# A change to a kernel

A Trainium2 kernel in raw Bass. Each change is traced through the code before it is run; then its result is given, and at the end why.

## The kernel

This version passes the check below. Parts that the changes do not touch are left out, as marked.

~~~python
from contextlib import ExitStack
import numpy as np
import concourse.bass as bass
from concourse import mybir
ALU = mybir.AluOpType
ACT = mybir.ActivationFunctionType
F32 = mybir.dt.float32
BF16 = mybir.dt.bfloat16
F16 = mybir.dt.float16
I32 = mybir.dt.int32
U16 = mybir.dt.uint16
ONLY_DVE = (mybir.EngineType.DVE,)
ONLY_PE = (mybir.EngineType.PE,)
P = 128
BANK = 512
# ... lines 16 to 24 left out
        self.staged = sem("sort_staged")
# ... lines 26 to 31 left out
        self.tr, self.trc, self.hmm, self.relu = sem("self_tr"), sem("self_trc"), sem("self_hmm"), sem("self_relu")
        self.var, self.std, self.ch = sem("self_var"), sem("self_std"), sem("self_ch")
        self.done, self.stored = sem("self_done"), sem("self_stored")
# ... lines 35 to 37 left out
        self.lo, self.lo0 = lo, lo0
        self.oht, self.smm, self.staged = sem("z_oht"), sem("z_smm"), sem("z_staged")
        self.chunk = [sem(f"z_chunk{k}") for k in range(5)]
        self.payload = sem("z_payload")
# ... lines 42 to 46 left out
        self.pst = own["pst"]
        self.oh = own["oh"]
        self.mm = own["mm"]
# ... lines 50 to 53 left out
        self.lo, self.lo0 = lo, lo0
        self.attr = attr
        self.oht = own["oht"]
        self.tr = own["tr"]
        self.trc = own["trc"]
        self.hmm = own["hmm"]
# ... lines 60 to 67 left out
        self.lo, self.lo0 = lo, lo0
        self.oht = own["oht"]
# ... lines 70 to 76 left out
        self.tr, self.trc, self.hmm, self.relu = sem("n0_tr"), sem("n0_trc"), sem("n0_hmm"), sem("n0_relu")
        self.var_a, self.std_a, self.rdy, self.nrm = sem("n0_var_a"), sem("n0_std_a"), sem("n0_rdy"), sem("n0_nrm")
        self.var_b, self.std_b, self.xnew = sem("n0_var_b"), sem("n0_std_b"), sem("n0_xnew")
        self.ptr, self.ptrc, self.pmm, self.pev = sem("n0_ptr"), sem("n0_ptrc"), sem("n0_pmm"), sem("n0_pev")
        self.ch = sem("n0_ch")
class NodeSems:
    def __init__(self, own, nth, steps):
        self.own, self.done, self.half = own, nth * steps, nth * (steps // 2) * 16
        self.var, self.std, self.ch, self.xnew = own["var"], own["std"], own["ch"], own["xnew"]
        self.xl, self.st, self.tab = ([own[f"{what}{k}"] for k in range(2)] for what in ("xl", "st", "tab"))
        self.ptr, self.ptrc, self.pmm, self.pev = own["ptr"], own["ptrc"], own["pmm"], own["pev"]
        self.tr, self.one = own["tr"], own["one"]
# ... lines 89 to 93 left out
        self.ch = sem("gin_ch")
# ... lines 95 to 98 left out
        self.mm = sem("gin_mm")
# ... lines 100 to 103 left out
        self.zev = sem("gin_zev")
        self.tab = sem("gin_tab")
def wait(eng, sem, value):
    if not isinstance(value, int) or value > 0:
        eng.wait_ge(sem, value)
class Chain:
    def __init__(self, eng, sem):
        self.eng, self.sem, self.base, self.n = eng, sem, 0, 0
    def begin(self, base):
        self.base, self.n = base, 0
    def post(self, ins):
        self.n += 1
        ins.then_inc(self.sem, 1)
# ... lines 117 to 121 left out
def gnn_program(nc, t, out):
    x, src, dst = t["x"], t["src"], t["dst"]
    edge_attr, edge_weight = t["edge_attr_128"], t["edge_weight"]
    N, D = x.shape
    E = src.shape[0]
    H = t["L1_gnn_W1_0"].shape[1]
    NB = -(-N // P)
    NP = NB * P
    EC = E // P
    ETAIL = E - EC * P
    COLS = EC + 1
    SG = 10
    SGROUPS = EC // SG
    assert SGROUPS * SG == EC and SGROUPS % 2 == 0 and ETAIL > 0
    G = 4
    RING = 8
    BODY = G * RING
    TILES = -(-((E + NB * (P - 1)) // P) // BODY) * BODY
# ... lines 140 to 146 stand in the diff
    ACCW = 132
    BSTEP = 7
    NSTEPS = NB // BSTEP
    assert NSTEPS * BSTEP == NB and NSTEPS % 2 == 0
    NCH = 25
    CH = N // NCH
    assert CH * NCH == N and CH <= BANK
# ... lines 154 to 158 left out
    with ctx:
        def sb(name, shape, dt=F32):
            return ctx.enter_context(nc.sbuf_tensor(name, shape, dt))
        def sem(name):
            return ctx.enter_context(nc.semaphore(name))
        def dram(name, shape, dt=F32):
            return nc.dram_tensor(name, shape, dt, kind="Internal").ap()
        pre_tab = dram("pre_tab", (NP, D))
# ... lines 167 to 177 stand in the diff
        work = sb("work", [P, 14720])
        pay_a = sb("pay_a", [P, TILES, FA])
        blk_a = sb("blk_a", [1, TILES], I32)
        def carver(region, start):
            at = [start]
            def take(shape, dt=F32):
                n = int(np.prod(shape))
                words = n if dt in (F32, I32) else n // 2
                v = region[:, at[0]:at[0] + words]
                at[0] += words
                assert at[0] <= region.shape[1], (at[0], region.shape)
                if dt is not F32:
                    v = v.bitcast(dt)
                if len(shape) == 2:
                    v = v.rearrange("p (a b) -> p a b", a=shape[0])
                elif len(shape) == 3:
                    v = v.rearrange("p (a b c) -> p a b c", a=shape[0], b=shape[1])
                return v
            return take
        acc = big[:, 0:NB * ACCW]
        side = big[:, NB * ACCW:2 * NB * ACCW]
        p_all = side[:, 0:NP]
        z_all = side[:, 0:NB * H]
        h_all = side[0:H, 0:NP]
# ... lines 202 to 207 stand in the diff
        before_h = sb("before_h", [P, P], BF16)
        onecol = sb("onecol", [P, 2 * P], BF16)
        ws_t = sb("ws_t", [P, D])
        wn_t = sb("wn_t", [P, D])
        bias0 = sb("bias0", [P, 2 * D], BF16)
        ones_h = sb("ones_h", [P, P], BF16)
        scale0 = sb("scale0", [P, 2 * D])
# ... lines 215 to 220 left out
        b2c = sb("b2c", [1, D])
        gamma2 = sb("gamma2", [P, D])
        beta2 = sb("beta2", [P, D])
        kaug = sb("kaug", [P, HROW])
        ka = sb("ka", [P, 2])
        a_all = sb("a_all", [P, NB])
        small = sb("small", [P, 16])
# ... lines 228 to 233 stand in the diff
        key_i = [take((COLS,), I32), take((COLS,), I32)]
        wt = take((COLS,))
        lo_a = take((COLS,), I32)
        pos_a = key_i[0]
        raw = take((4, P))
        raw_offs = take((2 * D,))
# ... lines 240 to 247 stand in the diff
        pos_f = take((COLS,))
        base = take((COLS,))
        eq = take((2, COLS + 1), BF16)
        cmp_a = eq.rearrange("p a c -> p (a c)")[:, 0:TILES]
        hi_h = take((COLS + 1,), BF16)[:, 0:COLS]
        tile_no = take((TILES,))
        base_lo = scan_a[0].bitcast(F16)[:, 0:COLS]
# ... lines 255 to 257 left out
        take = carver(side, 4 * COLS + 1024)
# ... lines 259 to 265 left out
        take = carver(side, 0)
        eq_b = take((2, TILES), BF16)
        cmp_b = eq_b[:, 0, :]
        blk_f = eq_b.rearrange("p a c -> p (a c)").bitcast(F32)[0:1, 0:TILES]
        hi_b = take((TILES,), BF16)
# ... lines 271 to 276 stand in the diff
        baseb_i = base_b.bitcast(I32)
        baseb_lo = scan_b[0].bitcast(F16)[:, 0:TILES]
        baseb_hi = scan_b[1].bitcast(BF16)[:, 0:TILES]
        hib_i = scan_b[0].bitcast(I32)
# ... lines 281 to 294 stand in the diff
        onehot = take((4, G, P))
        lo_bc = take((4, G * P))
        onehot_t = take((2, G * P))
        score = take((2, 4, G))
        attr = take((4, G, D))
# ... lines 300 to 307 stand in the diff
        blk_b = take((TILES,), I32)[0:1, :]
        pay_a_i = pay_a.bitcast(I32)
        take = carver(work, 0)
        xin = take((2, BSTEP, D))
        xnew = take((2, BSTEP, D))
        tabrow = take((2, BSTEP * HROW))
# ... lines 314 to 316 left out
        take = carver(work, 0)
# ... lines 318 to 325 left out
        take = carver(work, 0)
        bn_part = take((NCH, 6))
        bn_cols = take((8,))
        s_ident, s_onecol, s_before, s_fillsrc, s_init = (sem(n) for n in
            ("s_ident", "s_onecol", "s_before", "s_fillsrc", "s_init"))
        s_keyin, s_win, s_fill = (sem(n) for n in ("s_keyin", "s_win", "s_fill"))
# ... lines 332 to 337 stand in the diff
        s_pay = [sem(f"s_pay{k}") for k in range(3)]
        s_lot, s_lotc, s_lost, s_blkf, s_blkmm, s_pb = (sem(n) for n in
            ("s_lot", "s_lotc", "s_lost", "s_blkf", "s_blkmm", "s_pb"))
# ... lines 341 to 343 left out
        simple = {k: sem(f"sum_{k}") for k in ("zero", "pst", "oh", "mm", "acc")}
# ... lines 345 to 347 left out
        p0 = PassSems(0, 0, simple, got, 0)
        z1 = MessageSems(sem, got, per_pass, lo_in, 0)
        s1 = PassSems(0, GROUPS, simple, got, 0)
        p2 = PassSems(0, 2 * GROUPS, simple, got, 2 * per_pass)
        p3 = MlpSems({k: sem(f"p3_{k}") for k in names + ("tr", "trc", "hmm", "var", "std", "hch", "hid", "msg")},
                     got, 3 * per_pass, lo_in, per_lo, attr_in_sems)
        p4 = AttentionSems({k: sem(f"p4_{k}") for k in names + ("smm", "sc", "exp")},
                           got, 4 * per_pass, lo_in, 2 * per_lo)
        n0 = FirstNodeSems(sem)
# ... lines 357 to 359 left out
        gin = GinSems(sem)
# ... lines 361 to 363 left out
        ps_flat = ps[:, :, :].rearrange("p a b -> p (a b)")
        PAY = (0, 64, 448, TILES)
        ATTR_TOTAL = SGROUPS // 2 * 16 * SG
        HIST, SCAN, PLACE = 56, 152, 176
# ... lines 368 to 419 left out
        def node_sp(sp, n, table, to, kind):
# ... lines 421 to 430 left out
            def step(s, k, u):
# ... lines 432 to 435 left out
                if live(g, NSTEPS):
# ... lines 437 to 445 left out
                    if kind != 4:
                        sp.wait_ge(n.pev, g + (n.done + 1))
                        if kind == 2:
                            tab, row = q_tab, tabrow[:, kk, 0:BSTEP * D].rearrange("p (b f) -> p b f", f=D)
                        else:
                            tab, row = h_tab, tabrow[:, kk].rearrange("p (b f) -> p b f", f=HROW)
# ... lines 452 to 454 left out
        def _(sp):
# ... lines 456 to 479 left out
            sp.wait_ge(p0.acc, TILES)
# ... lines 481 to 488 left out
            def edge_in(p, attrs):
                def step(s, k, u):
                    if attrs:
                        wait(sp, p.tr, s - 3)
                        sp.dma_start(attr[:, k % 4], edges_a_v[:, bass.ds(s * G, G), 0:D]).then_inc(p.attr[k % 4], 16)
                    wait(sp, p.oht, s - 3)
                    sp.dma_start(lo_bc[:, k % 4, :], lo_rows[bass.ds(s * (G * P), G * P)].partition_broadcast(P)).then_inc(p.lo[k % 4], 16)
                run_steps(sp, GROUPS, RING, 0, step)
            sp.wait_ge(n0.pev, NSTEPS)
# ... lines 498 to 500 left out
            edge_in(z1, False)
            for h in range(RING):
                sp.wait_ge(got[h], 2 * per_pass)
            def chunk_in(s, k, u):
# ... lines 505 to 516 stand in the diff
            node_sp(sp, n3, x2_tab, x3_tab, 3)
            sp.wait_ge(n3.pev, n3.done + NSTEPS)
            for k in range(2):
                sp.wait_ge(n3.tab[k], n3.half + NSTEPS // 2 * 16)
                sp.wait_ge(n3.st[k], n3.half + NSTEPS // 2 * 16)
            edge_in(p4, False)
# ... lines 523 to 526 left out
        def _(pool):
            for k in key_i:
                pool.memset(k[:, EC:COLS], NOKEY)
            pool.memset(wt[:, EC:COLS], 0.0).then_inc(s_init, 1)
# ... lines 531 to 533 left out
            pool.memset(fill_a, 0.0).then_inc(s_fillsrc, 1)
            pool.memset(fill_b, 0.0).then_inc(s_fillsrc, 1)
# ... lines 536 to 545 left out
                               pattern=[[1, P]], channel_multiplier=-1).then_inc(s_before, 1)
            pool.wait_ge(s_onecol, 1)
# ... lines 548 to 554 stand in the diff
                pool.wait_ge(order.attr[k], s // 2 * 16 + 16)
                pool.wait_ge(order.staged, s * 4 + 4)
                for j in range(SG):
                    pool.indirect_dma_start(out=edges_a, out_offset=bass.IndirectOffsetOnAxis(ap=stage_pos[:, k, j:j + 1], axis=0),
                                            in_=stage_a[:, k, j, :], in_offset=None).then_inc(order.scat[k], 16)
            pool.wait_ge(order.attr[0], 16 * (SGROUPS // 2 + 1))
# ... lines 561 to 567 stand in the diff
                        pool.wait_ge(used, used0 + s - RING + 1)
                    for j in range(G):
# ... lines 570 to 597 stand in the diff
                act.activation(stage_a[rows_of, k, cols, D], lo_a[rows_of, at], ACT.Copy).then_inc(order.staged, 1)
                act.activation(stage_i[rows_of, k, cols, D + 1], key_i[1][rows_of, at], ACT.Copy).then_inc(order.staged, 1)
                act.activation(stage_a[rows_of, k, cols, D + 2], wt[rows_of, at], ACT.Copy).then_inc(order.staged, 1)
                act.activation(stage_pos[rows_of, k, cols], pos_a[rows_of, at], ACT.Copy).then_inc(order.staged, 1)
            act.wait_ge(s_keyin, 96)
            act.wait_ge(ranks.ranked, 1)
            for s in range(SGROUPS):
# ... lines 605 to 613 left out
                if s == 72:
                    act.wait_ge(own.done, NSTEPS)
# ... lines 616 to 618 left out
            for i in range(-1, NSTEPS + 3):
# ... lines 620 to 622 left out
                if 0 <= i + 1 < NSTEPS:
                    act.wait_ge(n0.tr, i + 2)
                    wait(act, n0.hmm, i)
                    act.activation(feat0[:, (i + 1) % 2], bank_slot((i + 1) % 2)[:, 0:BSTEP * D], ACT.Copy).then_inc(n0.trc, 1)
                if 0 <= i < NSTEPS:
                    act.wait_ge(n0.rdy, i + 1)
                    for j in range(BSTEP):
                        ins = act.activation(hid0[:, i % 3, j], hid0[:, i % 3, j], ACT.Identity,
                                             scale=mom_a[i % 2][7][:, j:j + 1], bias=mom_a[i % 2][1][:, j:j + 1])
                    ins.then_inc(n0.nrm, 1)
                if 0 <= i + 1 < NSTEPS:
                    act.wait_ge(n0.hmm, i + 2)
                    wait(act, n0.var_b, i - 1)
                    act.activation(hid0[:, (i + 1) % 3].rearrange("p b f -> p (b f)"), bank_slot((i + 1) % 2)[:, 0:BSTEP * D], ACT.Relu).then_inc(n0.relu, 1)
                if 0 <= i - 2 < NSTEPS:
                    g = i - 2
                    act.wait_ge(n0.ptr, g + 1)
                    act.activation(proj0[:, g % 2], bank_slot(g % 2)[:, 2 * BANK:2 * BANK + BSTEP * D], ACT.Copy).then_inc(n0.ptrc, 1)
                    act.wait_ge(n0.pmm, g + 1)
                    act.activation(z_all[:, g * (BSTEP * H):(g + 1) * (BSTEP * H)], bank_slot(g % 2)[:, 2 * BANK:2 * BANK + BSTEP * H], ACT.Copy).then_inc(n0.pev, 1)
# ... lines 643 to 645 left out
            act.wait_ge(s_pb, 2)
            for k in range(3):
                act.wait_ge(n0.st[k], (NSTEPS - k + 2) // 3 * 16)
# ... lines 649 to 661 stand in the diff
                    act.wait_ge(n.var, s + (n.done + 1))
                    act.activation(mom[6], mom[5], ACT.Sqrt).then_inc(n.std, 1)
                def evacuate(g, kk, gu):
                    act.wait_ge(n.ptr, g + (n.done + 1))
                    act.activation(proj_t[:, kk], bank_slot(kk)[:, 0:BSTEP * D], ACT.Copy).then_inc(n.ptrc, 1)
                    wait(act, n.tab[kk], gu * 16 + n.half)
                    act.wait_ge(n.pmm, g + (n.done + 1))
                    res = bank_slot(kk)[:, 0:BSTEP * 2 * D].rearrange("p (b f) -> p b f", f=2 * D)
                    if kind == 2:
                        act.activation(p_all[:, bass.ds(g * (BSTEP * D), BSTEP * D)].rearrange("p (b f) -> p b f", f=D), res[:, :, 0:D], ACT.Copy)
                        act.activation(tabrow[:, kk, 0:BSTEP * D].rearrange("p (b f) -> p b f", f=D), res[:, :, D:2 * D], ACT.Copy).then_inc(n.pev, 1)
                    else:
# ... lines 674 to 676 left out
                        act.activation(a_all[:, bass.ds(g * BSTEP, BSTEP)], res[:, :, D + 1:D + 2].rearrange("p b o -> p (b o)"), ACT.Copy).then_inc(n.pev, 1)
# ... lines 678 to 689 left out
            def gin_act(l):
                g = gin
                act.wait_ge(p2.mm, (l + 2) * GROUPS)
                act.activation(acc[:, UCUT:NB * H], ps_flat[:, UCUT:NB * H], ACT.Copy).then_inc(g.u, 1)
# ... lines 694 to 722 left out
            def mlp(s, k, u):
# ... lines 724 to 737 left out
                if live(g, GROUPS):
                    act.wait_ge(p.hid, g + 1)
                    wait(act, p.mm, g - 1)
                    for j in range(G):
                        ins = act.activation(msg[:, kk % 2, j], hid[:, kk % 2, j], ACT.Relu, scale=spread[:, kk, 2, j:j + 1])
# ... lines 743 to 753 left out
        def _(pe):
# ... lines 755 to 821 left out
            def group(s):
                sum_step(s, s % RING, s // RING)
# ... lines 824 to 872 left out
            END = PLACE + 2 * NB
# ... lines 874 to 885 left out
            pe.wait_ge(s_pb, 2)
            pe.wait_ge(p0.acc, TILES)
            for i in range(-1, NSTEPS + 2):
# ... lines 889 to 896 left out
                if 0 <= g < NSTEPS:
                    turned = bank_slot(g % 2)[:, 2 * BANK:4 * BANK]
                    pe.wait_ge(n0.xnew, g + 1)
                    wait(pe, n0.pev, g - 1)
# ... lines 901 to 903 left out
                if s < NSTEPS:
# ... lines 905 to 908 left out
                    m.then_inc(n0.hmm, 1)
                if 0 <= g < NSTEPS:
                    pe.wait_ge(n0.ptrc, g + 1)
                    for j in range(BSTEP):
                        m = pe.matmul(turned[:, j * H:(j + 1) * H], lhsT=proj0[:, g % 2, j * D:(j + 1) * D], rhs=w1[0][:, :], start=True, stop=True)
                    m.then_inc(n0.pmm, 1)
            pe.wait_ge(n0.pev, NSTEPS)
            def z_of(s, k, u):
                bl = load_blocks(ONLY_PE, blk_a, s)
                pe.wait_ge(z1.oht, s + 1)
# ... lines 919 to 926 stand in the diff
                for at in range(0, NB * H, BANK):
                    w = min(BANK, NB * H - at)
                    pe.matmul(ps_flat[:, at:at + w], lhsT=ident[:, :], rhs=z_all[:, at:at + w], start=True, stop=True, skip_group_check=True)
            def chunk_sum(s, k, u):
                bl = load_blocks(ONLY_PE, blk_b, s)
# ... lines 932 to 939 stand in the diff
                if live(g, GROUPS):
                    bl = load_blocks(ONLY_PE, blk_b, g)
                    pe.wait_ge(p2.oh, g + (2 * GROUPS + 1))
# ... lines 943 to 951 stand in the diff
                    g, (kk, gu) = s - 1, back(k, u, 1, 2)
                    front = bank_slot(k)
                    if live(s, NSTEPS) and kind == 2:
                        wait(pe, n.pev, s + (n.done - 1))
                        for j in range(BSTEP):
                            m = pe.transpose(front[:, j * D:(j + 1) * D], y_all[:, bass.ds(s * (BSTEP * P) + j * P, P)], ident[:, :])
                        m.then_inc(n.tr, 1)
                    if live(g, NSTEPS):
                        pe.wait_ge(n.xnew, g + (n.done + 1))
                        if kind == 3:
                            wait(pe, n.pev, g + (n.done - 1))
# ... lines 963 to 965 left out
                    if live(g, NSTEPS):
                        pe.wait_ge(n.ptrc, g + (n.done + 1))
# ... lines 968 to 1016 left out
            def mlp(s, k, u):
# ... lines 1018 to 1024 left out
                if live(g, GROUPS):
                    bl = load_blocks(ONLY_PE, blk_a, g)
# ... lines 1027 to 1051 left out
            def attend(s, k, u):
                g, (kk, gu) = s - 1, back(k, u, 1, RING)
                if live(g, GROUPS):
                    bl = load_blocks(ONLY_PE, blk_a, g)
# ... lines 1056 to 1061 left out
                if live(g, GROUPS):
# ... lines 1063 to 1068 left out
                    m.then_inc(q.mm, 1)
            run_steps(pe, GROUPS, RING, 4, attend)
        @block.vector
        def _(dve):
# ... lines 1073 to 1091 left out
            ch(dve.tensor_copy(kaug[:, D:D + 2], ps[:, 3, 0:2]))
            ch(dve.memset(pos_f, 0.0))
            ch(dve.memset(small[:, :], 0.0))
            assert ch.n == PREP, ch.n
            dve.wait_ge(s_keyin, 96)
            ch = Chain(dve, s_sort)
# ... lines 1098 to 1103 stand in the diff
            def hist(s, k, u):
                wait(dve, o.hist, s - 1)
                dve.tensor_scalar(eq[:, k, 0:COLS], hi_h, iota[:, bass.ds(s, 1)], None, ALU.is_equal).then_inc(o.eqh, 1)
            run_steps(dve, NB, 2, 0, hist)
            dve.wait_ge(o.hist, NB)
            counts = bank_slot(0)[:, 0:COLS]
            ch.post(dve.tensor_copy(base, counts))
# ... lines 1111 to 1177 left out
            dve.scalar_tensor_tensor(out=bias0[:, :], in0=bias_part[2], scalar=bias_sel[:, 2:3], in1=bias_part[0], op0=ALU.mult, op1=ALU.add).then_inc(own.bias, 1)
            for s in range(NSTEPS):
# ... lines 1180 to 1183 left out
                dve.wait_ge(own.hmm, s + 1)
                dve.tensor_scalar(self_hid.rearrange("p b f -> p (b f)"), front, 0.0, None, ALU.max).then_inc(own.relu, 1)
                dve.wait_ge(own.relu, s + 1)
                for j in range(BSTEP):
                    ins = dve.bn_stats(self_stats[:, j, :], self_hid[:, j])
# ... lines 1189 to 1192 left out
                for j in range(BSTEP):
                    ins = dve.tensor_scalar(self_hid[:, j], self_hid[:, j], self_mom[4][:, j:j + 1], self_mom[7][:, j:j + 1], ALU.subtract, ALU.mult)
# ... lines 1195 to 1198 left out
                dve.tensor_tensor(part, part, self_hid, ALU.add).then_inc(own.done, 1)
                dve.wait_ge(own.done, s + 1)
            dve.wait_ge(own.stored, 16)
            dve.memset(acc[:, 0:NP], 0.0).then_inc(p0.zero, 1)
            dve.wait_ge(p0.zero, 1)
            AHEAD = 2
            def stage_edges(p, s, k):
                dve.tensor_copy(pst[:, k], pay_a[:, bass.ds(s * G, G), :]).then_inc(p.pst, 1)
            def weighted_onehot(p, k, j, scale):
                ins = dve.tensor_scalar(onehot[:, k % 4, j], iota[:, :], pst[:, k, j, 0:1], scale, ALU.is_equal, ALU.mult)
                if j == G - 1:
                    ins.then_inc(p.oh, 1)
            def add_tile(p, bl, g, j, pitch, width, tile_sums):
# ... lines 1212 to 1218 stand in the diff
                dve.memset(acc[:, 0:words], 0.0).then_inc(p.zero, 1)
                dve.wait_ge(p.zero, 1)
            def sum_step(s, k, u):
                if live(s, GROUPS):
                    stage_edges(p0, s, k)
                    dve.wait_ge(p0.pst, s + 1)
# ... lines 1225 to 1227 left out
                if live(g, GROUPS):
                    bl = load_blocks(ONLY_DVE, blk_a, g)
                    dve.wait_ge(p0.mm, g + 1)
                    for j in range(G):
                        add_tile(p0, bl, g, j, D, D, ps[:, kk, j * D:(j + 1) * D])
            def group(s):
                sum_step(s, s % RING, s // RING)
            def hist_b(r, k):
                dve.wait_ge(o.hist, r + (NB - 1))
                dve.tensor_scalar(eq_b[:, k, :], hi_b, iota[:, bass.ds(r, 1)], None, ALU.is_equal).then_inc(o.eqh, 1)
            def place_b(r, k):
                dve.wait_ge(o.took, r * 2 + (NB - 2))
                dve.tensor_copy(block_row_b[:, k, :], ident[:, bass.ds(r, 1)].to_broadcast([P, P]))
                dve.tensor_scalar(eq_b[:, k, :], hi_b, iota[:, bass.ds(r, 1)], None, ALU.is_equal).then_inc(o.eqp, 1)
            def take_b(q, k, h):
                dve.wait_ge(o.pos, q + (NB + 1))
                dve.wait_ge(o.took, q + NB)
                dve.sem_inc(begun, 1)
                cols = slice(2 * BANK * h, min(TILES, 2 * BANK * (h + 1)))
                dve.copy_predicated(posb_f[:, cols], eq_b[:, k, cols].bitcast(U16), ps_flat[:, 4 * BANK + cols.start:4 * BANK + cols.stop]).then_inc(o.took, 1)
# ... lines 1248 to 1325 left out
            END = PLACE + 2 * NB
# ... lines 1327 to 1339 left out
            group(END + 4)
            dve.scalar_tensor_tensor(out=pos_b, in0=pos_b, scalar=float(2 * TILES), in1=hib_i, op0=ALU.mult, op1=ALU.add).then_inc(s_pb, 1)
            group(END + 5)
            ch.post(dve.tensor_scalar(lo_tmp_b, pay_a_i[:, :, 1], P - 1, None, ALU.bitwise_and))
            group(END + 6)
            dve.tensor_copy(blk_f, blk_a[0:1, :]).then_inc(s_blkf, 1)
# ... lines 1346 to 1357 stand in the diff
            for s in range(GROUPS, GROUPS + 2):
                group(s)
            dve.wait_ge(p0.acc, TILES)
            dve.wait_ge(s_pb, 2)
            c = Chain(dve, n0.ch)
            c.begin(0)
            for i in range(NSTEPS + 2):
                if i < NSTEPS:
                    m = mom_a[i % 2]
                    dve.wait_ge(n0.relu, i + 1)
                    for j in range(BSTEP):
                        ins = dve.bn_stats(stats0[0][:, j, :], hid0[:, i % 3, j])
# ... lines 1370 to 1372 left out
                if g >= 0:
# ... lines 1374 to 1376 left out
                    for j in range(BSTEP):
                        xn = xn0[:, g % 3, j]
                        ins = dve.tensor_scalar(xn, xn, mb[4][:, j:j + 1], mb[7][:, j:j + 1], ALU.subtract, ALU.mult)
                    ins.then_inc(n0.xnew, 1)
                if i < NSTEPS:
                    dve.wait_ge(n0.std_a, i + 1)
                    c(dve.reciprocal(m[7], m[6]))
                    dve.scalar_tensor_tensor(out=m[1], in0=m[4], scalar=-1.0, in1=m[7], op0=ALU.mult, op1=ALU.mult).then_inc(n0.rdy, 1)
                g = i - 1
                if 0 <= g < NSTEPS:
# ... lines 1387 to 1393 left out
                    for j in range(BSTEP):
                        ins = dve.bn_stats(stats0[1][:, j, :], xn0[:, g % 3, j])
# ... lines 1396 to 1398 left out
            def node_dve(n, kind):
                c = Chain(dve, n.ch)
                def step(s, k, u):
# ... lines 1402 to 1404 left out
                    if kind != 4:
                        wait(dve, n.ptr, s + (n.done - 1))
# ... lines 1407 to 1420 left out
                    for j in range(BSTEP):
                        ins = dve.bn_stats(stats[:, j, :], xn[:, j])
                    c(ins)
                    mean_var(c, stats, mom, 1e-5).then_inc(n.var, 1)
                    dve.wait_ge(n.std, s + (n.done + 1))
                    c(dve.reciprocal(mom[7], mom[6]))
                    for j in range(BSTEP):
                        ins = dve.tensor_scalar(xn[:, j], xn[:, j], mom[4][:, j:j + 1], mom[7][:, j:j + 1], ALU.subtract, ALU.mult)
                    ins.then_inc(n.xnew, 1)
                    assert c.n == COUNT, (kind, c.n, COUNT)
                COUNT = {2: 9, 3: 9, 4: 12}[kind]
                CHAIN0 = {2: 0, 3: 9 * NSTEPS, 4: 18 * NSTEPS}[kind]
                if kind == 3:
# ... lines 1434 to 1454 stand in the diff
                g = gin
                c = Chain(dve, g.ch)
                c.begin(l * GIN_CHAIN)
                dve.wait_ge(p2.mm, (l + 2) * GROUPS)
                dve.tensor_copy(acc[:, 0:4 * BANK], ps_flat[:, 0:4 * BANK]).then_inc(g.u, 1)
                def affine(part, done, cols, gain, shift):
                    c(dve.bn_aggr(cols[:, 0:2], part))
                    dve.tensor_scalar(cols[:, 2:3], cols[:, 1:2], 1e-5, None, ALU.add).then_inc(g.var, 1)
                    dve.wait_ge(g.std, 2 * l + done)
# ... lines 1464 to 1466 left out
                    dve.tensor_tensor(cols[:, 6:7], shift, cols[:, 7:8], ALU.subtract).then_inc(g.aff, 1)
                for n in range(NCH):
                    dve.wait_ge(g.relu, l * NSTEPS + min(NSTEPS, -(-(n + 1) * CH // (BSTEP * P))))
                    ins = dve.bn_stats(bn_part[0:H, n, :], h_all[:, n * CH:(n + 1) * CH])
# ... lines 1471 to 1474 left out
                for n in range(NCH):
                    dve.wait_ge(g.ev, l * NCH + n + 1)
                    ins = dve.bn_stats(bn_part[:, n, :], y_all[:, n * CH:(n + 1) * CH])
                c(ins)
                affine(bn_part.rearrange("p n f -> p (n f)"), 2, bn_cols, col_d[l][:, 1:2], col_d[l][:, 2:3])
                assert c.n == GIN_CHAIN, c.n
                for n in range(5):
                    part = y_all[:, n * (N // 5):(n + 1) * (N // 5)]
                    dve.wait_ge(g.ybn, 5 * l + n + 1)
                    dve.scalar_tensor_tensor(out=part, in0=part, scalar=0.01, in1=part, op0=ALU.mult, op1=ALU.max).then_inc(g.act, 1)
# ... lines 1485 to 1492 stand in the diff
            p = p3
            dve.wait_ge(n2.pev, n2.done + NSTEPS)
            for k in range(2):
                dve.wait_ge(n2.st[k], n2.half + NSTEPS // 2 * 16)
                dve.wait_ge(n2.tab[k], n2.half + NSTEPS // 2 * 16)
            zero_acc(p, NP)
            def mlp(s, k, u):
                turn, (kt, ut) = s - AHEAD, back(k, u, AHEAD, RING)
                g, kk = s - (AHEAD + 3), (k - (AHEAD + 3)) % RING
                done, kd = s - (AHEAD + 6), (k - (AHEAD + 6)) % 2
                if live(done, GROUPS):
                    bl = load_blocks(ONLY_DVE, blk_a, done)
                def add(j):
                    if live(done, GROUPS):
                        add_tile(p, bl, done, j, D, D, ps[:, 4 + kd, j * P:(j + 1) * P])
                std = spread[:, kk % 4, 1, :]
                def shift(j):
                    v = hid[:, kk % 2, j]
                    return dve.scalar_tensor_tensor(out=v, in0=beta2[:, :], scalar=std[:, j:j + 1], in1=v, op0=ALU.mult, op1=ALU.add)
                if live(s, GROUPS):
# ... lines 1513 to 1519 stand in the diff
                if live(g, GROUPS):
                    dve.wait_ge(p.std, g + 1)
                    wait(dve, p.msg, g - 1)
                    dve.reciprocal(spread[:, kk % 4, 2, :], std).then_inc(p.hch, 1)
                    dve.tensor_tensor(hid[:, kk % 2], hidden_bank(kk).rearrange("p (j f) -> p j f", f=D),
# ... lines 1525 to 1531 stand in the diff
                    shift(0)
                    shift(1)
                add(3)
# ... lines 1535 to 1541 left out
            dve.wait_ge(n3.pev, n3.done + NSTEPS)
            for k in range(2):
                dve.wait_ge(n3.st[k], n3.half + NSTEPS // 2 * 16)
                dve.wait_ge(n3.tab[k], n3.half + NSTEPS // 2 * 16)
            zero_acc(q, NB * ACCW)
            def attend(s, k, u):
                turn, (kt, ut) = s - AHEAD, back(k, u, AHEAD, RING)
                g, (kk, gu) = s - (AHEAD + 2), back(k, u, AHEAD + 2, RING)
                done, kd = s - (AHEAD + 5), (k - (AHEAD + 5)) % 2
                if live(done, GROUPS):
                    bl = load_blocks(ONLY_DVE, blk_a, done)
                if live(s, GROUPS):
# ... lines 1554 to 1560 stand in the diff
                    dve.wait_ge(q.smm, g + 1)
                    dve.wait_ge(q.got[kk], gu * (16 * G) + (q.got0 + 16 * G))
                    dve.tensor_tensor(sc[0], ps[:, kk % 2, 0:G], other, ALU.add).then_inc(q.sc, 1)
                    dve.wait_ge(q.sc, g * 3 + 1)
                    dve.scalar_tensor_tensor(out=sc[1], in0=sc[0], scalar=0.2, in1=sc[0], op0=ALU.mult, op1=ALU.max).then_inc(q.sc, 1)
# ... lines 1566 to 1571 left out
                if live(done, GROUPS):
                    dve.wait_ge(q.mm, done + 1)
# ... lines 1574 to 1601 left out
~~~

## The check

Each version is built for the chip and then run in the instruction-level simulator with its race detector on. The run must end, and the outputs must be finite and agree with the reference within bounds. A version can fail by a data race, a semaphore race, a deadlock, NaN or inf, wrong values, a read of memory that it has not written, or a refusal by the build. The simulator fills memory that was never written with NaN and refuses most reads of bytes that still belong to an earlier tile.

## Change 1, to the kernel above

~~~diff
--- before.py
+++ after.py
@@ -140,7 +140,8 @@
     GROUPS = TILES // G
     ITERS = TILES // BODY
     FA = 3
-    ROW_B = H + 2
+    H3 = 3 * H
+    ROW_B = H3 + 4
     CHUNK = 4 * G
     EROW = D + FA
     HROW = D + 2
@@ -167,11 +168,11 @@
         x1_tab = dram("x1_tab", (NP, D))
         x2_tab = dram("x2_tab", (NP, D))
         x3_tab = dram("x3_tab", (NP, D))
-        z_tab = dram("z_tab", (NP, H))
+        z_tab = dram("z_tab", (NP, H3), BF16)
         q_tab = dram("q_tab", (NP, D))
         h_tab = dram("h_tab", (NP, HROW))
         edges_a = dram("edges_a", (P * TILES, EROW))
-        rows_b = dram("rows_b", (P * 2 * TILES, ROW_B))
+        rows_b = dram("rows_b", (P * 2 * TILES, ROW_B), BF16)
         lo_rows = dram("lo_rows", (TILES * P,))
         pool_words = 2 * 12936
         big = sb("big", [P, pool_words])
@@ -202,6 +203,7 @@
         y_all = acc[:, 0:NP]
         ident = sb("ident", [P, P])
         iota = sb("iota", [P, P])
+        iota_h = sb("iota_h", [P, P], BF16)
         iota_p = sb("iota_p", [P, 1])
         ones = sb("ones", [P, P])
         before_f = sb("before_f", [P, P])
@@ -228,6 +230,8 @@
         small_i = sb("small_i", [P, 4], I32)
         eps2 = sb("eps2", [P, 1])
         spread = sb("spread", [P, 4, 3, G])
+        z_rest = sb("z_rest", [P, BSTEP, H])
+        lo_chunk = sb("lo_chunk", [P, 5, 4 * G])
         square = sb("square", [P, G, P])
         ps = ctx.enter_context(nc.psum_tensor("ps", [P, 8, BANK], F32))
         take = carver(side, 0)
@@ -240,8 +244,7 @@
         raw_bias = take((2 * D,))
         scan_a = [take((COLS,)), take((COLS,))]
         block_row_a = take((2, P), BF16)
-        assert COLS * 6 + 1152 <= 11568
-        take = carver(side, 11568)
+        take = carver(side, 6 * COLS + 1152)
         tile_h = take((TILES,), F16)
         take = carver(acc, 0)
         hi_i = take((COLS,), I32)
@@ -271,6 +274,7 @@
         base_b = take((TILES,))
         scan_b = [take((TILES,)), take((TILES,))]
         posb_f = take((TILES,))
+        take = carver(side, NB * H + TILES * 3 // 2 + NB * H3 // 2)
         pos_b = take((TILES,), I32)
         block_row_b = take((2, P), BF16)
         lo_tmp_b = posb_f.bitcast(I32)
@@ -281,14 +285,17 @@
         take = carver(side, 2 * TILES + TILES // 2)
         lot_tmp = take((16, P))[0:TILES // 16]
         take = carver(side, NB * H)
-        pb_a = take((TILES, 2))
+        pb_a = take((TILES, 3), BF16)
+        z3 = take((NB, 3, H), BF16)
+        z3_flat = z3.rearrange("p b c f -> p (b c f)")
+        z_blocks = z_all.rearrange("p (b f) -> p b f", f=H)
         take = carver(work, 0)
         stage_a = take((2, SG * EROW)).rearrange("p s (j f) -> p s j f", f=EROW)
         stage_i = stage_a.bitcast(I32)
         stage_pos = take((2, SG), I32)
         FILL = 44
         fill_a = take((FILL, EROW))
-        fill_b = take((FILL, ROW_B))
+        fill_b = take((FILL, ROW_B), BF16)
         take = carver(work, 0)
         rows = take((RING * G * HROW,))
         pst = take((RING, G, FA))
@@ -300,8 +307,11 @@
         attr_t = take((2, G * P))
         hid = take((2, G, D))
         msg = take((2, G, D))
-        message = rows[:, 0:RING * G * ROW_B].rearrange("p (k j f) -> p k j f", k=RING, j=G)
-        chunk = rows[:, 0:5 * CHUNK * ROW_B].rearrange("p (k j f) -> p k j f", k=5, j=CHUNK)
+        rows_h = rows.bitcast(BF16)
+        message = rows_h[:, 0:RING * G * ROW_B].rearrange("p (k j f) -> p k j f", k=RING, j=G)
+        chunk = rows_h[:, 0:5 * CHUNK * ROW_B].rearrange("p (k j f) -> p k j f", k=5, j=CHUNK)
+        onehot_h = onehot[:, 0:2].rearrange("p a g q -> p (a g q)").bitcast(BF16).rearrange("p (a g q) -> p a g q", a=4, g=G)
+        onehot_th = onehot_t[:, 0].bitcast(BF16).rearrange("p (a q) -> p a q", a=2)
         take = carver(work, 9400)
         pay_b = take((TILES, 2))
         pay_b_i = pay_b.bitcast(I32)
@@ -332,6 +342,7 @@
         s_prep, s_prep_mm = sem("s_prep"), sem("s_prep_mm")
         s_sort = sem("s_sort")
         begun = sem("begun")
+        s_split, s_z3 = sem("s_split"), sem("s_z3")
         ranks = RankSems(sem)
         order = ScatterSems(sem)
         own = SelfSems(sem)
@@ -505,12 +516,14 @@
                 wait(sp, s1.mm, s * 4 + (GROUPS - 16))
                 sp.sem_inc(begun, 1)
                 wait(sp, z1.payload, s - 4)
+                sp.sem_inc(begun, 1)
+                wait(sp, s_pb, s - 2)
                 sp.dma_start(chunk[:, k], rows_b_v[:, bass.ds(s * CHUNK, CHUNK), :]).then_inc(z1.chunk[k], 16)
             run_steps(sp, TILES // CHUNK, 5, 0, chunk_in)
             for s in range(NSTEPS):
-                sp.wait_ge(gin.zev, s + 1)
+                sp.wait_ge(s_z3, NSTEPS + s + 1)
                 sp.dma_start(blocks_of(z_tab, s),
-                             z_all[:, s * BSTEP * H:(s + 1) * BSTEP * H].rearrange("p (b f) -> p b f", f=H)).then_inc(gin.tab, 16)
+                             z3[:, s * BSTEP:(s + 1) * BSTEP].rearrange("p b c f -> p b (c f)")).then_inc(gin.tab, 16)
             node_sp(sp, n2, x1_tab, x2_tab, 2)
             sp.wait_ge(n2.pev, n2.done + NSTEPS)
             edge_in(p3, True)
@@ -548,7 +561,7 @@
             pool.memset(onecol[:, P - 1:P], 1.0).then_inc(s_onecol, 1)
             pool.wait_ge(s_fillsrc, 2)
             pool.memset(fill_a[:, :, D:D + 1], -1.0).then_inc(s_fillsrc, 1)
-            pool.memset(fill_b[:, :, H:H + 1], -1.0).then_inc(s_fillsrc, 1)
+            pool.memset(fill_b[:, :, H3:H3 + 1], -1.0).then_inc(s_fillsrc, 1)
             pool.wait_ge(s_fill, 16 * 2 * (TILES // FILL))
             for s in range(SGROUPS):
                 k = s % 2
@@ -561,7 +574,20 @@
             pool.wait_ge(order.staged, 4 * (SGROUPS + 1))
             pool.indirect_dma_start(out=edges_a, out_offset=bass.IndirectOffsetOnAxis(ap=stage_pos[0:ETAIL, 0, 0:1], axis=0),
                                     in_=stage_a[0:ETAIL, 0, 0, :], in_offset=None).then_inc(order.scatt, 16)
-            def gathers(p, table, width, pay, used, used0):
+            def split(s, ready, l):
+                pool.wait_ge(ready, s + 1)
+                z = z_blocks[:, s * BSTEP:(s + 1) * BSTEP, :]
+                parts = [z3[:, s * BSTEP:(s + 1) * BSTEP, c, :] for c in range(3)]
+                done = 3 * (l * NSTEPS + s)
+                pool.tensor_copy(parts[0], z).then_inc(s_split, 1)
+                pool.wait_ge(s_split, done + 1)
+                pool.tensor_tensor(z_rest[:, :, :], z, parts[0], ALU.subtract).then_inc(s_split, 1)
+                pool.wait_ge(s_split, done + 2)
+                pool.tensor_copy(parts[1], z_rest[:, :, :]).then_inc(s_split, 1)
+                pool.wait_ge(s_split, done + 3)
+                pool.tensor_tensor(parts[2], z_rest[:, :, :], parts[1], ALU.subtract).then_inc(s_z3, 1)
+                pool.wait_ge(s_z3, l * NSTEPS + s + 1)
+            def gathers(p, table, width, pay, used, used0, ring):
                 for s in range(GROUPS):
                     k = s % RING
                     if s >= RING:
@@ -570,28 +596,33 @@
                         at, e = (k * G + j) * width, s * G + j
                         if p is p0 and e in PAY:
                             pool.wait_ge(s_pay[PAY.index(e)], 16)
-                        pool.indirect_dma_start(out=rows[:, at:at + width], out_offset=None, in_=table,
+                        pool.indirect_dma_start(out=ring[:, at:at + width], out_offset=None, in_=table,
                                                 in_offset=bass.IndirectOffsetOnAxis(ap=pay[:, e, 1:2], axis=0)).then_inc(p.got[k], 16)
             for k in range(2):
                 pool.wait_ge(order.scat[k], ATTR_TOTAL)
             pool.wait_ge(order.scatt, 16)
-            gathers(p0, x, D, pay_a_i, p0.mm, 0)
+            gathers(p0, x, D, pay_a_i, p0.mm, 0, rows)
+            for s in range(NSTEPS):
+                split(s, n0.pev, 0)
             for s in range(GROUPS):
                 k = s % RING
                 pool.wait_ge(z1.staged, 2 * s + 2)
                 for j in range(G):
                     pool.indirect_dma_start(out=rows_b, out_offset=bass.IndirectOffsetOnAxis(ap=pos_b[:, s * G + j:s * G + j + 1], axis=0),
                                             in_=message[:, k, j, :], in_offset=None).then_inc(got[k], 16)
+            for s in range(NSTEPS):
+                split(s, gin.zev, 1)
+            pool.wait_ge(s_pb, TILES // CHUNK + 2)
             pool.wait_ge(gin.tab, 16 * NSTEPS)
-            gathers(p2, z_tab, H, pay_b_i, p2.mm, 2 * GROUPS)
+            gathers(p2, z_tab, H3, pay_b_i, p2.mm, 2 * GROUPS, rows_h)
             for k in range(2):
                 pool.wait_ge(n2.tab[k], n2.half + NSTEPS // 2 * 16)
             pool.wait_ge(p3.zero, 1)
-            gathers(p3, q_tab, D, pay_a_i, p3.hmm, 0)
+            gathers(p3, q_tab, D, pay_a_i, p3.hmm, 0, rows)
             for k in range(2):
                 pool.wait_ge(n3.tab[k], n3.half + NSTEPS // 2 * 16)
             pool.wait_ge(p4.zero, 1)
-            gathers(p4, h_tab, HROW, pay_a_i, p4.mm, 0)
+            gathers(p4, h_tab, HROW, pay_a_i, p4.mm, 0, rows)
         @block.scalar
         def _(act):
             def stage(s, k, rows_of, cols, at):
@@ -649,13 +680,14 @@
             def message_out(s, k, u):
                 act.wait_ge(z1.smm, s + 1)
                 wait(act, got[k], u * (16 * G) + z1.got0)
-                act.activation(message[:, k, :, 0:H], ps[:, k % 4, 0:G * H].rearrange("p (j f) -> p j f", f=H), ACT.Copy).then_inc(z1.staged, 1)
-                act.activation(message[:, k, :, H:ROW_B], pb_a[:, bass.ds(s * G, G), :], ACT.Copy).then_inc(z1.staged, 1)
+                act.activation(message[:, k, :, 0:H3], ps[:, k % 4, 0:G * H3].rearrange("p (j f) -> p j f", f=H3), ACT.Copy).then_inc(z1.staged, 1)
+                act.activation(message[:, k, :, H3:H3 + 3], pb_a[:, bass.ds(s * G, G), :], ACT.Copy).then_inc(z1.staged, 1)
             run_steps(act, GROUPS, RING, 0, message_out)
             def payload(s, k, u):
                 act.wait_ge(z1.chunk[k], u * 16 + 16)
-                act.activation(pay_b[:, bass.ds(s * CHUNK, CHUNK), 0], chunk[:, k, :, H], ACT.Copy)
-                act.activation(pay_b_i[:, bass.ds(s * CHUNK, CHUNK), 1], chunk[:, k, :, H + 1], ACT.Copy).then_inc(z1.payload, 1)
+                wait(act, s1.mm, s * 4 + (GROUPS - 16))
+                act.activation(lo_chunk[:, k, :], chunk[:, k, :, H3], ACT.Copy)
+                act.activation(pay_b[:, bass.ds(s * CHUNK, CHUNK), 0], chunk[:, k, :, H3], ACT.Copy).then_inc(z1.payload, 1)
             run_steps(act, TILES // CHUNK, 5, 0, payload)
             def node_act(n, kind):
                 def root(s):
@@ -919,8 +951,9 @@
                 wait(pe, z1.staged, 2 * s - 6)
                 pe.sem_inc(begun, 1)
                 for j in range(G):
-                    m = pe.matmul(ps[:, k % 4, j * H:(j + 1) * H], lhsT=onehot_t[:, k % 2, j * P:(j + 1) * P], rhs=z_all[:, bass.ds(bl[j] * H, H)], start=True, stop=True)
+                    m = pe.matmul(ps[:, k % 4, j * H3:(j + 1) * H3], lhsT=onehot_th[:, k % 2, j * P:(j + 1) * P], rhs=z3_flat[:, bass.ds(bl[j] * H3, H3)], start=True, stop=True)
                 m.then_inc(z1.smm, 1)
+            pe.wait_ge(s_z3, NSTEPS)
             run_steps(pe, GROUPS, RING, 0, z_of)
             pe.wait_ge(z1.staged, 2 * GROUPS)
             def own_z():
@@ -932,8 +965,8 @@
                 pe.wait_ge(s1.oh, s + (GROUPS + 1))
                 pe.sem_inc(begun, 1)
                 for j in range(G):
-                    m = pe.matmul(ps_flat[:, bass.ds(bl[j] * H, H)], lhsT=onehot[:, k % 4, j], rhs=chunk[:, k // 4, k % 4 * G + j, 0:H],
-                                  start=False, stop=True, skip_group_check=True)
+                    m = pe.matmul(ps_flat[:, bass.ds(bl[j] * H, H)].unsqueeze(1).to_broadcast([P, 3, H]), lhsT=onehot_h[:, k % 4, j],
+                                  rhs=chunk[:, k // 4, k % 4 * G + j, 0:H3].rearrange("p (c f) -> p c f", f=H), start=False, stop=True, skip_group_check=True)
                 m.then_inc(s1.mm, 1)
             def gather_sum(s, k, u):
                 g, (kk, gu) = s - 1, back(k, u, 1, RING)
@@ -943,9 +976,9 @@
                     pe.wait_ge(got[kk], gu * (16 * G) + (p2.got0 + 16 * G))
                     pe.sem_inc(begun, 1)
                     for j in range(G):
-                        at = (kk * G + j) * H
-                        m = pe.matmul(ps_flat[:, bass.ds(bl[j] * H, H)], lhsT=onehot[:, kk % 4, j], rhs=rows[:, at:at + H],
-                                      start=False, stop=True, skip_group_check=True)
+                        at = (kk * G + j) * H3
+                        m = pe.matmul(ps_flat[:, bass.ds(bl[j] * H, H)].unsqueeze(1).to_broadcast([P, 3, H]), lhsT=onehot_h[:, kk % 4, j],
+                                      rhs=rows_h[:, at:at + H3].rearrange("p (c f) -> p c f", f=H), start=False, stop=True, skip_group_check=True)
                     m.then_inc(p2.mm, 1)
             def node_pe(n, kind):
                 def step(s, k, u):
@@ -1098,6 +1131,7 @@
             o = ranks
             assert NB <= 256
             ch.post(dve.tensor_copy(tile_h, tile_no))
+            ch.post(dve.tensor_copy(iota_h[:, :], iota[:, :]))
             ch.post(dve.tensor_scalar(hi_i, key_i[0], 7, None, ALU.arith_shift_right))
             ch(dve.tensor_scalar(lo_a, key_i[0], P - 1, None, ALU.bitwise_and))
             ch(dve.tensor_copy(hi_h, hi_i))
@@ -1212,7 +1246,7 @@
                 wait(dve, p.acc, g * G + (p.first * G + j))
                 o = acc[:, bass.ds(bl[j] * pitch, width)]
                 dve.tensor_tensor(o, o, tile_sums, ALU.add).then_inc(p.acc, 1)
-            def plain_onehot(p, k, lo):
+            def plain_onehot(p, k, lo, onehot):
                 dve.tensor_tensor(onehot[:, k % 4], iota[:, :].unsqueeze(1).to_broadcast([P, G, P]),
                                   lo.to_broadcast([P, G, P]), ALU.is_equal).then_inc(p.oh, 1)
             def zero_acc(p, words):
@@ -1346,12 +1380,13 @@
             dve.wait_ge(s_pb, 1)
             group(END + 7)
             ch(dve.tensor_copy(pb_a[:, :, 0], lo_tmp_b))
-            for s in range(END + 8, END + 12):
+            group(END + 8)
+            ch(dve.tensor_copy(pb_a[:, :, 2], pay_a[:, :, 0]))
+            for s in range(END + 9, END + 12):
                 group(s)
             dve.wait_ge(s_blkmm, 1)
             group(END + 12)
-            dve.scalar_tensor_tensor(out=pb_a[:, :, 1].rearrange("p (c t) -> p c t", c=4), in0=ps[:, 4:8, 0:TILES // 4], scalar=float(P),
-                                     in1=pay_a[:, :, 0].rearrange("p (c t) -> p c t", c=4), op0=ALU.mult, op1=ALU.add).then_inc(s_pb, 1)
+            dve.tensor_copy(pb_a[:, :, 1].rearrange("p (c t) -> p c t", c=4), ps[:, 4:8, 0:TILES // 4]).then_inc(s_pb, 1)
             for s in range(END + 13, END + 20):
                 group(s)
             laps(dve, (END + 20) // RING, GROUPS // RING, sum_step)
@@ -1434,21 +1469,26 @@
                     dve.memset(tabrow, 1.0).then_inc(n.one, 1)
                 run_steps(dve, NSTEPS, 2, 0, step)
                 dve.wait_ge(n.xnew, n.done + NSTEPS)
-            def turned_onehot(p, k, u):
+            def turned_onehot(p, k, u, turned):
                 dve.wait_ge(p.lo[k % 4], u * 32 + (p.lo0 + k // 4 * 16 + 16))
-                dve.tensor_scalar(onehot_t[:, k % 2], lo_bc[:, k % 4], iota_p[:, 0:1], None, ALU.is_equal).then_inc(p.oht, 1)
+                dve.tensor_scalar(turned[:, k % 2], lo_bc[:, k % 4], iota_p[:, 0:1], None, ALU.is_equal).then_inc(p.oht, 1)
             dve.wait_ge(n0.pev, NSTEPS)
             for k in range(3):
                 dve.wait_ge(n0.st[k], (NSTEPS - k + 2) // 3 * 16)
             def turn(s, k, u):
                 wait(dve, z1.smm, s - 1)
-                turned_onehot(z1, k, u)
+                turned_onehot(z1, k, u, onehot_th)
             run_steps(dve, GROUPS, RING, 0, turn)
             def chunk_onehot(s, k, u):
+                c = k // 4
                 if k % 4 == 0:
-                    dve.wait_ge(z1.chunk[k // 4], u * 16 + 16)
+                    dve.wait_ge(z1.payload, u * 5 + (c + 1))
+                    dve.scalar_tensor_tensor(out=pay_b_i[:, bass.ds(u * (5 * CHUNK) + c * CHUNK, CHUNK), 1], in0=chunk[:, c, :, H3 + 1], scalar=float(P),
+                                             in1=chunk[:, c, :, H3 + 2], op0=ALU.mult, op1=ALU.add).then_inc(s_pb, 1)
                 wait(dve, s1.mm, s + (GROUPS - 3))
-                plain_onehot(s1, k, chunk[:, k // 4, k % 4 * G:(k % 4 + 1) * G, H + 0:H + 1])
+                for j in range(G):
+                    ins = dve.tensor_scalar(onehot_h[:, k % 4, j], iota_h[:, :], lo_chunk[:, c, k % 4 * G + j:k % 4 * G + j + 1], None, ALU.is_equal)
+                ins.then_inc(s1.oh, 1)
             run_steps(dve, GROUPS, 20, 0, chunk_onehot)
             GIN_CHAIN = 10
             def gin_dve(l):
@@ -1485,8 +1525,9 @@
             gin_dve(0)
             def gathered_onehot(s, k, u):
                 wait(dve, p2.mm, s + (2 * GROUPS - 3))
-                plain_onehot(p2, k, pay_b[:, bass.ds(s * G, G), 0:1])
+                plain_onehot(p2, k, pay_b[:, bass.ds(s * G, G), 0:1], onehot_h)
             dve.wait_ge(z1.payload, TILES // CHUNK)
+            dve.wait_ge(s_pb, TILES // CHUNK + 2)
             run_steps(dve, GROUPS, RING, 0, gathered_onehot)
             gin_dve(1)
             node_dve(n2, 2)
@@ -1513,7 +1554,7 @@
                     stage_edges(p, s, k)
                 if live(turn, GROUPS):
                     wait(dve, p.hmm, turn - 1)
-                    turned_onehot(p, kt, ut)
+                    turned_onehot(p, kt, ut, onehot_t)
                 if live(done, GROUPS):
                     dve.wait_ge(p.mm, done + 1)
                 add(0)
@@ -1525,7 +1566,7 @@
                                       gamma2[:, :].unsqueeze(1).to_broadcast([P, G, D]), ALU.mult).then_inc(p.hch, 1)
                 add(1)
                 if live(g, GROUPS):
-                    plain_onehot(p, kk, pst[:, kk, :, 0:1])
+                    plain_onehot(p, kk, pst[:, kk, :, 0:1], onehot)
                 add(2)
                 if live(g, GROUPS):
                     dve.wait_ge(p.hch, g * 2 + 2)
@@ -1554,7 +1595,7 @@
                     stage_edges(q, s, k)
                 if live(turn, GROUPS):
                     wait(dve, q.smm, turn - 1)
-                    turned_onehot(q, kt, ut)
+                    turned_onehot(q, kt, ut, onehot_t)
                 if live(g, GROUPS):
                     sc = [score[:, kk % 2, f, :] for f in range(4)]
                     other = rows[:, kk * G * HROW:(kk + 1) * G * HROW].rearrange("p (j f) -> p j f", f=HROW)[:, :, D + 1]
~~~

### Trace

**Step 1. Hunks, in order.**
- H3 = 3·H and ROW_B = H3+4 replace ROW_B = H+2.
- `z_tab` and `rows_b` become BF16, and `z_tab` has H3 columns.
- New SBUF tensors are `iota_h`, `z_rest` and `lo_chunk`.
- `tile_h` moves to 6·COLS+1152, and `pos_b` and `block_row_b` move behind a new `z3`.
- `pb_a` becomes (TILES,3) BF16, and `fill_b` becomes BF16.
- `message`, `chunk`, `onehot_h` and `onehot_th` are BF16 views.
- Semaphores `s_split` and `s_z3` are new. SP chunk loads also wait on `s_pb`, and the `z_tab` store waits on `s_z3`.
- Pool gains `split`, and `gathers` gains a ring argument.
- ACT changes the message and payload copies.
- PE changes `z_of`, and both sums write a broadcast PSUM output.
- DVE adds an `iota_h` copy, three `pb_a` columns, per-tile chunk one-hots and `pay_b_i`.

**Step 2. Sizes.** The old constant 11568 equals 6.5·TILES+128 for TILES=1760, which also fits FILL=44 and BODY=32. So GROUPS=440 and there are 110 chunks of 16. `pool_words` = 2·98·132 gives NB=98, NSTEPS=14, NP=12544. The `p0.zero` memset spans NP with pitch D, so D=128 and HROW=130. H is not printed; NB·H must fit 4096 PSUM words, and 32 is taken. Then H3=96 and ROW_B=100.
- `rows` is 8·4·130 = 4160 words, or 8320 BF16. `chunk` needs 5·16·100 = 8000, `message` 3200, the p2 ring 3072. All fit.
- `work`: 2620+20+5764+2200 = 10604, below 14720.
- `onehot_h`: two of four slots hold 1024 words, or 2048 BF16 = 4·4·128. `onehot_th`: 512 words, or 2·512. Both shapes agree.
- `side`: `pb_a` 3136–5776, `z3` 5776–10480, `pos_b` 10480–12240, `block_row_b` 12240–12368, within 12936.
- New tensors add about 1.4 KiB; the full total cannot be formed.

**Step 3. Does `tile_h` meet a live buffer?** EC is a multiple of 20, and 1640 or 1660 fits TILES=1760, so it starts at 10998 or 11118 and runs 880 words, inside `pos_b`. It is clear of `block_row_b`. `posb_f` ends at 5.5·1760 = 9680, also clear. The collision matters if `tile_h` is read after `pos_b` is first written. Those reads, and the sizes of the scratch at `4 * COLS + 1024`, are left out. This stays open, with nothing printed that makes it a fault.

**Step 4. `split` on Pool.** The Trainium skill's GPSIMD page says successive Pool instructions do not order the cores, and asks for a wait. Each stage has one: s=0, l=0 waits `s_split` 1, 2, 3 and then `s_z3` 1. At s=13 `done`=39, waits 40–42, and `s_z3` 14. At l=1, s=0 `done`=42, `s_z3` 15. `z_rest` is rewritten only after the previous `s_z3` wait. All operands are SBUF. Three BF16 parts carry 8 bits each, enough for an fp32 significand.

Does the l=1 split overwrite `z3` under `z_of`? Pool has waited `z1.staged` up to 880, ACT posts that after `z1.smm`, so PE has finished. SP waits `NSTEPS + s + 1` = 15..28, matching the second round.

**Step 5. Other tenants of `side`.** `lo_tmp_b` (7920–9680) is consumed before `s_pb` reaches 2. `n0.pev` follows PE's wait on `s_pb`, and `z3` is written only after `n0.pev`. `h_all` covers partitions 0–H-1 over all 12544 columns, hitting `z3` and `pos_b`. gin(0) starts after all chunk sums, themselves behind SP's `got[h] >= 2 * per_pass`, so the scatters have read `pos_b`. The second `z3` write follows `gin.zev`, produced after ACT has evacuated all of `y_all`. gin(1) comes after the p2 gathers, which wait for `gin.tab`. Ordered.

**Step 6. Message rows.** ACT writes columns 0–95 and 96–98; the scatter sends 100. Is column 99 unwritten memory? The p0 gathers filled `rows` words 0–4095, and the message occupies words 0–1599. Column 99 is odd, hence the upper half of an fp32, a finite BF16. No consumer reads column 99. `fill_b` was fully zeroed, then -1 at column 96.

`pb_a`: column 0 is at most 127, column 1 a block number, column 2 a lane or -1; all are exact in BF16. The index H3+1·128 + H3+2 equals the old expression. Column 2's `ch` call precedes the `s_pb`=2 increment on the in-order DVE.

**Step 7. Chunk loop.** SP for chunk s waits `s_pb >= s-2`. The DVE instruction for chunk s-5 brings `s_pb` to 2+(s-5)+1 = s-2: exact. At s=5 this is 3; at s=109 it is 107. `z1.payload >= s-4` and `s1.mm >= 4s+424` cover ACT and PE.

ACT `payload` rewrites `lo_chunk[k]` after `s1.mm >= 4s+424`, so the groups of chunk s-5 have consumed it. DVE waits `u*5+c+1`: u=0, c=0 gives 1; u=21, c=4 gives 110. The direct `z1.chunk` wait is gone from DVE, but ACT waited for the same DMA before posting. Payload s needs only chunk s-5, so no cycle appears. `s_pb` ends at 112 = `TILES // CHUNK + 2`, which DVE and Pool both await; DVE alone increments it.

**Step 8. One-hots.** Four slots of `onehot_h` with `s1.mm >= s+437` mean slot s-4 is free. `s1.oh` is posted by the last of four DVE instructions on a strict FIFO engine. `onehot_th` has two slots and waits `z1.smm >= s-1`. `iota_h` is written in the sort chain, whose later `ch` calls wait on counts past it. Whether another engine waits for an absolute `s_sort` value is not printed.

**Step 9. PE.** `z_of` writes 4·96 = 384 columns of one bank, with both operands BF16, after `s_z3 >= 14`. The sums write `ps_flat[...]` as [P,3,H] with a zero step, so each PSUM element is named three times in one matmul. Would only the last part land? The PSUM page describes a non-first matmul as adding element by element where the bit is set; `own_z` with `start=True` has set all bits, so three streamed adds give z0+z1+z2. Blocks of 32 stay inside a bank. The Trainium skill does not say how a repeated destination inside one matmul behaves, and its warning about repeated destinations concerns DMA. If the simulator kept one write, values would be badly wrong.

**Step 10. p2.** Gathers of width 96 land at (k·4+j)·96 in `rows_h`, and PE reads the same offset. Earlier `chunk` readers are done through `s_pb` 112 and gin(0). p3 returns to fp32 `rows` after `p3.zero`.

**Step 11. Forecast.** No printed line gives a race, hang or illegal shape. The riskiest new access is the zero-step PSUM output, closed by element-wise accumulation over bits set in `own_z`; its fallback failure is wrong values. Next comes `tile_h` inside `pos_b`, dependent on lines left out. A pass is the likelier result.

Verdict before the run: it passes the check (chance of passing: 66 in 100).

### Result

The version was refused by the build.

~~~text
AssertionError: Matmult output 0 (ps): the access pattern [[4096, 128], [0, 3], [1, 32]] ([step, count] pairs, steps in elements) names some elements more than once. No semaphore wait can go between two writes of one instruction, and bass does not define which of them stays (an accumulating DMA loses additions). Name each element once, or split the instruction into several, each waiting for the one before to complete.
  line 785, in gnn_program: @block.tensor
  line 1042, in _: run_steps(pe, GROUPS, 20, 0, chunk_sum)
  line 387, in run_steps: step(s, s, 0)
  line 968, in chunk_sum: m = pe.matmul(ps_flat[:, bass.ds(bl[j] * H, H)].unsqueeze(1).to_broadcast([P, 3, H]), lhsT=onehot_h[:, k % 4, j],
~~~

## Why change 1 failed

Another version passed the same check. Against the failing version:

~~~diff
--- before.py
+++ after.py
@@ -965,8 +965,9 @@
                 pe.wait_ge(s1.oh, s + (GROUPS + 1))
                 pe.sem_inc(begun, 1)
                 for j in range(G):
-                    m = pe.matmul(ps_flat[:, bass.ds(bl[j] * H, H)].unsqueeze(1).to_broadcast([P, 3, H]), lhsT=onehot_h[:, k % 4, j],
-                                  rhs=chunk[:, k // 4, k % 4 * G + j, 0:H3].rearrange("p (c f) -> p c f", f=H), start=False, stop=True, skip_group_check=True)
+                    for c in range(3):
+                        m = pe.matmul(ps_flat[:, bass.ds(bl[j] * H, H)], lhsT=onehot_h[:, k % 4, j],
+                                      rhs=chunk[:, k // 4, k % 4 * G + j, c * H:(c + 1) * H], start=False, stop=True, skip_group_check=True)
                 m.then_inc(s1.mm, 1)
             def gather_sum(s, k, u):
                 g, (kk, gu) = s - 1, back(k, u, 1, RING)
@@ -977,8 +978,9 @@
                     pe.sem_inc(begun, 1)
                     for j in range(G):
                         at = (kk * G + j) * H3
-                        m = pe.matmul(ps_flat[:, bass.ds(bl[j] * H, H)].unsqueeze(1).to_broadcast([P, 3, H]), lhsT=onehot_h[:, kk % 4, j],
-                                      rhs=rows_h[:, at:at + H3].rearrange("p (c f) -> p c f", f=H), start=False, stop=True, skip_group_check=True)
+                        for c in range(3):
+                            m = pe.matmul(ps_flat[:, bass.ds(bl[j] * H, H)], lhsT=onehot_h[:, kk % 4, j],
+                                          rhs=rows_h[:, at + c * H:at + (c + 1) * H], start=False, stop=True, skip_group_check=True)
                     m.then_inc(p2.mm, 1)
             def node_pe(n, kind):
                 def step(s, k, u):
~~~

The message names the matmul in `chunk_sum`. Its output is `ps_flat[:, bass.ds(bl[j] * H, H)].unsqueeze(1).to_broadcast([P, 3, H])`, which becomes `[[4096, 128], [0, 3], [1, 32]]`: 8 banks of 512 words make the 4096 row, the middle dimension has step 0 and count 3, and H is 32. One instruction therefore names each of 32 PSUM words three times per partition. The rule that decides the case comes from the message: each element of an output is to be named once, because no semaphore wait can go between two writes of one instruction and which of them stays is undefined. The refusal comes while the program is being built, at the first such matmul reached.

`gather_sum` has the same output pattern; the message does not name it, because the build had already stopped.

The repair's `for c in range(3):` loops issue three matmuls, each with the plain output `ps_flat[:, bass.ds(bl[j] * H, H)]` and one H-wide part of the right operand. This removes the repeated destination in both places, so it cures the cause. With `start=False` the three instructions accumulate; the PSUM skill page says MATMULs start and complete in program order, so `m.then_inc` on the last one still covers the others.

On a chip. The build refuses this version, so no program exists and nothing reaches a chip.

The trace in hindsight. Step 9 went wrong. It reached the exact operand, "[P,3,H] with a zero step, so each PSUM element is named three times", and asked the right question. It then closed it with "three streamed adds give z0+z1+z2", drawn from the PSUM page's element-by-element rule, which describes accumulation onto earlier contents and does not promise separate adds for one instruction's repeated destination. It set the DMA page's "Name each element once" aside as a DMA matter and expected at worst wrong values. The printed `.unsqueeze(1).to_broadcast([P, 3, H])` on an output was enough to raise a build refusal, a class that step 11 excluded with "illegal shape".

Step 2 took H as 32, which the message confirms. The open question on `tile_h` in steps 3 and 11 is not a second fault shown here: the repair leaves that placement alone and the version passes.

To carry over. When a change puts `to_broadcast` or another zero step with a count above 1 on an instruction's output, treat it as a repeated destination that this builder refuses, even where the instruction accumulates into that output; a broadcast read is a different case.
